# A change to a kernel

A Trainium2 kernel in Tile for eight cores. Each change is traced through the code before it is run; then its result is given, and at the end why.

## The inputs

From the reference program:

~~~python
kernel_name = 'mk_adaln_d1_jaxref_r8_5d3679'
~~~

The reference program's inputs, by name, type and shape, before any split over the cores:

~~~text
L0_attn_x: bfloat16 [4, 1024, 256]
L0_attn_ln1_w: bfloat16 [256]
L0_attn_in_proj_w: bfloat16 [4256, 256]
L0_attn_conv_w: bfloat16 [2176, 1, 4]
L0_attn_conv_b: bfloat16 [2176]
L0_attn_A_log: bfloat16 [32]
L0_attn_D_param: bfloat16 [32]
L0_attn_dt_bias: bfloat16 [32]
L0_attn_mnorm_w: bfloat16 [2048]
L0_attn_out_proj_w: bfloat16 [256, 2048]
L0_attn_ln2_w: bfloat16 [256]
L0_attn_mlp_in_w: bfloat16 [2048, 256]
L0_attn_mlp_out_w: bfloat16 [256, 1024]
L0_ffn_weight: bfloat16 [256, 256]
L0_ffn_rram_variation: bfloat16 [256, 256]
L0_c: bfloat16 [4, 256]
L0_wmod: bfloat16 [256, 1536]
~~~

## The kernel

This version passes the check below.

~~~python
import functools
from concourse import mybir
import concourse.bass as bass
from concourse.libnrt import (
    PhysicalAddress,
    get_dma_mask_from_physical,
    logical_to_physical_core_id,
    TRN2_NUM_CORES_PER_NODE,
)
from concourse.kernels.custom_comms.operand import DstId, remote_transfer
BF = mybir.dt.bfloat16
F32 = mybir.dt.float32
F16 = mybir.dt.float16
ALU = mybir.AluOpType
AF = mybir.ActivationFunctionType
AX = mybir.AxisListType
def input_shard_spec():
    ab = ("core_a", "core_b")
    return {
        "L0_attn_x": (ab, None, None),
        "L0_c": (ab, None),
        "L0_attn_A_log": ("hbm",),
        "L0_attn_D_param": ("hbm",),
        "L0_attn_dt_bias": ("hbm",),
        "L0_attn_mnorm_w": ("hbm",),
        "L0_attn_out_proj_w": (None, "hbm"),
    }
@functools.cache
def _phys(slot):
    return [
        logical_to_physical_core_id(lg, slot, trn_type="TRN2")
        for lg in range(TRN2_NUM_CORES_PER_NODE)
    ]
def _route(arm, rank_to):
    ph = _phys(arm.node_id_4 & 1)
    lg = ph.index(arm.pa.phys)
    dst = ph[lg - lg % 8 + rank_to]
    pa = PhysicalAddress.from_phys(dst)
    return DstId(rid=pa.rid, pnc=pa.pnc), get_dma_mask_from_physical(arm.pa.phys, dst)
def _mask_to(arm, rank_from, rank_to):
    ph = _phys(arm.node_id_4 & 1)
    lg = ph.index(arm.pa.phys)
    base = lg - lg % 8
    return get_dma_mask_from_physical(ph[base + rank_from], ph[base + rank_to])
def _rank(arm):
    ph = _phys(arm.node_id_4 & 1)
    return ph.index(arm.pa.phys) % 8
def kernel(tc, ins, outs):
    nc = tc.nc
    V, S, G, T = nc.vector, nc.scalar, nc.gpsimd, nc.tensor
    i_ = {k.replace("L0_attn_", "").replace("L0_ffn_", "").replace("L0_", ""): v for k, v in ins.items()}
    pid = nc.sync.partition_id()
    q = pid % 2
    from contextlib import ExitStack
    ENG = mybir.EngineType
    es = ExitStack()
    with es:
        es.enter_context(tc.manual_schedule(engines={ENG.PE, ENG.Activation, ENG.DVE, ENG.Pool, ENG.SP}))
        P = es.enter_context(tc.sbuf_pool(name="const", bufs=1))
        W1 = es.enter_context(tc.sbuf_pool(name="w1", bufs=1))
        W2 = es.enter_context(tc.sbuf_pool(name="w2", bufs=2))
        W4 = es.enter_context(tc.sbuf_pool(name="w4", bufs=7))
        XSP = es.enter_context(tc.sbuf_pool(name="xs", bufs=1))
        PG = es.enter_context(tc.psum_pool(name="pg", bufs=2))
        PX = es.enter_context(tc.psum_pool(name="px", bufs=3))
        PY = es.enter_context(tc.psum_pool(name="py", bufs=2))
        PD = es.enter_context(tc.psum_pool(name="pd", bufs=1))
        def pg(name="pg", dt=F32, n=512):
            return PG.tile([128, n], dt, name=name, tag="pg")
        BLK = [(0, 512), (512, 256), (768, 256)]
        NB = len(BLK)
        x = i_["x"]
        xT = XSP.tile([128, 2, 1024], BF, name="xT", tag="XS2")
        ipw = i_["in_proj_w"]
        wx = P.tile([128, 2, 1024], BF, name="wx")
        wz = P.tile([128, 2, 1024], BF, name="wz")
        wbc = P.tile([128, 2, 128], BF, name="wbc")
        wdt = P.tile([128, 2, 16], BF, name="wdt")
        wmod = XSP.tile([128, 2, 1536], BF, name="wmod", tag="XS3")
        wmv = i_["wmod"][:, :].rearrange("(k p) n -> p k n", p=128)
        hv = P.tile([16, 2], BF, name="hv")
        cw = P.tile([128, 9, 4], BF, name="cw")
        cb = P.tile([128, 9], BF, name="cb")
        cwd, cbd = i_["conv_w"], i_["conv_b"]
        wo = P.tile([128, 8, 256], BF, name="wo")
        wmi = P.tile([128, 2, 2048], BF, name="wmi")
        wmo = P.tile([128, 8, 256], BF, name="wmo")
        wf = W1.tile([128, 2, 256], BF, name="wf")
        wr = W1.tile([128, 2, 256], BF, name="wr")
        xown = [P.tile([128, 2, n // 2], BF, name="xown%d" % i) for i, (_, n) in enumerate(BLK)]
        hown = [P.tile([128, 2, n // 2], BF, name="hown%d" % i) for i, (_, n) in enumerate(BLK)]
        def vecload(name, src, cols, eng):
            t = P.tile([128, cols], BF, name=name)
            eng.dma_start(out=t[:], in_=src.rearrange("(k p) -> p k", p=128))
            return t
        nc.sync.dma_start_transpose(out=xT[:, :, 0:512], in_=x[0, 0:512, :])
        c_sb = vecload("c_sb", i_["c"][0, :], 2, nc.scalar)
        nc.scalar.dma_start(out=wmod[:, :, 0:512], in_=wmv[:, :, 0:512])
        nc.sync.dma_start_transpose(out=xT[:, :, 512:1024], in_=x[0, 512:1024, :])
        ln1 = vecload("ln1", i_["ln1_w"][:], 2, nc.scalar)
        nc.sync.dma_start_transpose(out=wbc[:], in_=ipw[4096:4224, :])
        nc.sync.dma_start_transpose(out=wdt[:], in_=ipw[bass.ds(q * 16 + 4224, 16), :])
        nc.scalar.dma_start(out=cw[:, 8, :], in_=cwd[2048:2176, :, :].rearrange("p o t -> p (o t)"))
        nc.scalar.dma_start(out=cb[:, 8:9], in_=cbd[2048:2176].unsqueeze(1))
        nc.sync.dma_start_transpose(out=wx[:], in_=ipw[bass.ds(q * 1024 + 2048, 1024), :])
        nc.sync.dma_start(out=hv[:, 0:1], in_=i_["A_log"][:].unsqueeze(1))
        nc.sync.dma_start(out=hv[:, 1:2], in_=i_["dt_bias"][:].unsqueeze(1))
        nc.sync.dma_start(
            out=cw[:, 0:8, :],
            in_=cwd[bass.ds(q * 1024, 1024), :, :].rearrange("(k p) o t -> p k (o t)", p=128),
        )
        nc.sync.dma_start(
            out=cb[:, 0:8], in_=cbd[bass.ds(q * 1024, 1024)].rearrange("(k p) -> p k", p=128)
        )
        nc.sync.dma_start_transpose(out=wz[:], in_=ipw[bass.ds(q * 1024, 1024), :])
        for i, (t0, n) in enumerate(BLK):
            nc.sync.dma_start(out=xown[i][:], in_=xT[:, :, bass.ds(q * (n // 2) + t0, n // 2)])
        S.preload_act_table_set("natural_log_exp_and_others")
        onesm = P.tile([128, 128], BF, name="onesm")
        V.memset(onesm[:], 1.0 / 256.0)
        epsc = P.tile([128, 2], F32, name="epsc")
        V.memset(epsc[:, 0:1], 1e-5)
        V.memset(epsc[:, 1:2], 1e-19)
        ident = P.tile([128, 128], BF, name="ident")
        V.memset(ident[:], 1.0)
        G.affine_select(
            out=ident[:], in_=ident[:], pattern=[[1, 128]], compare_op=ALU.is_equal,
            fill=0.0, base=0, channel_multiplier=-1,
        )
        cenm = P.tile([128, 2, 128], BF, name="cenm")
        V.memset(cenm[:, 0, :], -1.0 / 256.0)
        V.tensor_tensor(out=cenm[:, 1, :], in0=ident[:], in1=onesm[:], op=ALU.subtract)
        ones1 = P.tile([128, 128], BF, name="ones1")
        V.memset(ones1[:], 1.0)
        caus = P.tile([128, 64], F32, name="caus")
        G.memset(caus[:], 1.0)
        for hf in range(2):
            G.affine_select(
                out=caus[64 * hf : 64 * hf + 64, :], in_=caus[64 * hf : 64 * hf + 64, :],
                pattern=[[1, 64]], compare_op=ALU.is_ge, fill=0.0, base=0, channel_multiplier=-1,
            )
        rmask = P.tile([128, 8, 64], BF, name="rmask")
        G.memset(rmask[:], 1.0)
        G.memset(rmask[:, :, 0:1], 0.0)
        KL8 = P.tile([128, 8, 192], F16, name="KL8")
        MV8 = P.tile([128, 16, 8, 64], F16, name="MV8")
        dgz = nc.dram_tensor("dgz", [2, 16, 16, 16, 64], F16)
        KL = [KL8[:, 4 * g : 4 * g + 4, :] for g in range(2)]
        mk = P.tile([128, 64], F16, name="mk")
        mt = P.tile([128, 64], F16, name="mt")
        G.memset(mk[96:128, :], -20000.0)
        G.affine_select(out=mk[96:128, :], in_=mk[96:128, :], pattern=[[1, 64]], compare_op=ALU.is_ge,
                        fill=0.0, base=-2, channel_multiplier=-2)
        G.memset(mt[96:128, :], 1.0)
        G.affine_select(out=mt[96:128, :], in_=mt[96:128, :], pattern=[[1, 64]], compare_op=ALU.is_ge,
                        fill=0.0, base=0, channel_multiplier=-2)
        G.affine_select(out=mt[96:128, :], in_=mt[96:128, :], pattern=[[-1, 64]], compare_op=ALU.is_ge,
                        fill=0.0, base=1, channel_multiplier=2)
        G.memset(MV8[64:96, :, :, :].rearrange("p a b c -> p (a b c)").bitcast(F32), 0.0)
        for g in range(2):
            nc.sync.dma_start(
                out=dgz[:, :, :, 8 * g : 8 * g + 8, :].rearrange("r q h c t -> (r q) h c t"), in_=MV8[64:96, :, :, :]
            )
        for g in range(2):
            G.memset(KL[g].rearrange("p a b -> p (a b)").bitcast(F32), 0.0)
            G.memset(KL[g][64:96, :, :], 1.0)
            G.tensor_copy(out=KL[g][96:128, :, 64:128], in_=mk[96:128, :].unsqueeze(1).to_broadcast([32, 4, 64]))
        mhi = P.tile([128, 1], F32, name="mhi")
        mlo = P.tile([128, 1], F32, name="mlo")
        selr = P.tile([128, 16], F16, name="selr")
        idv = ident[:].rearrange("p (g e h) -> p g e h", e=2, h=16)
        V.tensor_reduce(out=mhi[:], in_=idv[:, :, 0, :], axis=AX.XY, op=ALU.add)
        V.tensor_reduce(out=mlo[:], in_=idv[:, :, 1, :], axis=AX.XY, op=ALU.add)
        V.tensor_reduce(
            out=selr[:], in_=ident[:].rearrange("p (g h) -> p h g", h=16), axis=AX.X, op=ALU.max
        )
        G.tensor_copy(out=MV8[0:64, :, 0, :], in_=selr[0:64, :].unsqueeze(2).to_broadcast([64, 16, 64]))
        G.tensor_copy(out=MV8[96:128, :, 0, :], in_=mt[96:128, :].unsqueeze(1).to_broadcast([32, 16, 64]))
        for r0, r1 in ((0, 64), (96, 128)):
            v = MV8[r0:r1, :, :, :].rearrange("p a b c -> p (a b c)").bitcast(F32).rearrange("p (a b c) -> p a b c", a=16, b=8)
            for c in range(1, 8):
                G.tensor_copy(out=v[:, :, c, :], in_=v[:, :, 0, :])
        xn = P.tile([128, 2, 1024], BF, name="xn")
        xTs = P.tile([128, 2, 4, 8, 2, 64], BF, name="xTs")
        BT = P.tile([128, 1024], BF, name="BT")
        GC = P.tile([128, 2, 1024], BF, name="GC")
        sz = P.tile([128, 8, 1024], BF, name="sz")
        mod = P.tile([128, 12], F32, name="mod")
        ca1 = P.tile([128, 2], F32, name="ca1")
        sc = P.tile([128, 2], BF, name="sc")
        cf = P.tile([128, 2], F32, name="cf")
        def modcols(j0, j1):
            mp = pg("mp")
            for j in range(j0, j1):
                for kt in range(2):
                    T.matmul(
                        mp[:, j : j + 1], lhsT=wmod[:, kt, 128 * j : 128 * j + 128],
                        rhs=sc[:, kt : kt + 1], start=(kt == 0), stop=(kt == 1),
                    )
            V.tensor_copy(out=mod[:, j0:j1], in_=mp[:, j0:j1])
        def f32vec(name, src, cols):
            t = P.tile([128, cols], F32, name=name)
            V.tensor_copy(out=t[:], in_=src)
            return t
        def rsqrt(out, src, scale):
            lv = W1.tile([128, src.shape[-1]], F32, name="lv", tag="lv")
            S.activation(out=lv[:], in_=src, func=AF.Ln, bias=epsc[:, 0:1], scale=scale)
            S.activation(out=out, in_=lv[:], func=AF.Exp, scale=-0.5)
        nrm = [{}, {}]
        def n1(b):
            d = nrm[b]
            tk = slice(512 * b, 512 * b + 512)
            mean = pg("mean")
            for kt in range(2):
                T.matmul(mean[:], lhsT=onesm[:], rhs=xT[:, kt, tk], start=(kt == 0), stop=(kt == 1))
            d["xc"] = xc = W2.tile([128, 2, 512], BF, name="xc", tag="dty")
            d["sq"] = sq = W1.tile([128, 2, 512], BF, name="sq", tag="s%d" % b)
            for kt in range(2):
                V.tensor_tensor(out=xc[:, kt, :], in0=xT[:, kt, tk], in1=mean[:], op=ALU.subtract)
                S.activation(out=sq[:, kt, :], in_=xc[:, kt, :], func=AF.Square)
        def n2(b):
            d = nrm[b]
            xc, sq = d["xc"], d["sq"]
            var = pg("var")
            for kt in range(2):
                T.matmul(var[:], lhsT=onesm[:], rhs=sq[:, kt, :], start=(kt == 0), stop=(kt == 1))
            rs = W2.tile([128, 512], BF, name="rs")
            rsqrt(rs[:], var[:], 1.0)
            V.tensor_tensor(out=xc[:], in0=xc[:], in1=rs[:].unsqueeze(1).to_broadcast([128, 2, 512]), op=ALU.mult)
        def n3(b):
            d = nrm[b]
            xc = d["xc"]
            d["sq2"] = sq2 = W1.tile([128, 2, 512], BF, name="sq2", tag="s%d" % (2 + b))
            d["hT"] = hT = W1.tile([128, 2, 512], BF, name="hT", tag="s%d" % (4 + b))
            for kt in range(2):
                V.tensor_scalar(
                    out=hT[:, kt, :], in0=xc[:, kt, :], scalar1=ca1[:, kt : kt + 1],
                    scalar2=mod[:, kt : kt + 1], op0=ALU.mult, op1=ALU.add,
                )
                S.activation(out=sq2[:, kt, :], in_=hT[:, kt, :], func=AF.Square)
        def n4(b):
            d = nrm[b]
            hT, sq2 = d["hT"], d["sq2"]
            tk = slice(512 * b, 512 * b + 512)
            var2 = pg("var2")
            for kt in range(2):
                T.matmul(var2[:], lhsT=onesm[:], rhs=sq2[:, kt, :], start=(kt == 0), stop=(kt == 1))
            rs2 = W2.tile([128, 512], BF, name="rs2", tag="rs")
            rsqrt(rs2[:], var2[:], 1.0)
            V.tensor_tensor(
                out=xn[:, :, tk], in0=hT[:], in1=rs2[:].unsqueeze(1).to_broadcast([128, 2, 512]), op=ALU.mult
            )
            for i, (t0, n) in enumerate(BLK):
                if t0 // 512 == b:
                    nc.sync.dma_start(out=hown[i][:], in_=hT[:, :, bass.ds(q * (n // 2) + t0 % 512, n // 2)])
        V.tensor_scalar(out=cf[:], in0=c_sb[:], scalar1=-1.0, scalar2=80.0, op0=ALU.mult, op1=ALU.min)
        S.activation(out=cf[:], in_=cf[:], func=AF.Exp)
        n1(0)
        n1(1)
        V.tensor_scalar(out=cf[:], in0=cf[:], scalar1=1.0, scalar2=None, op0=ALU.add)
        V.reciprocal(out=cf[:], in_=cf[:])
        V.tensor_tensor(out=sc[:], in0=cf[:], in1=c_sb[:], op=ALU.mult)
        modcols(0, 4)
        V.tensor_scalar(out=ca1[:], in0=mod[:, 2:4], scalar1=1.0, scalar2=None, op0=ALU.add)
        n2(0)
        n3(0)
        ln1f = f32vec("ln1f", ln1[:], 2)
        for w in (wbc, wdt):
            for kt in range(2):
                V.tensor_scalar(out=w[:, kt, :], in0=w[:, kt, :], scalar1=ln1f[:, kt : kt + 1], scalar2=None, op0=ALU.mult)
        wdt8 = P.tile([128, 2, 8, 16], BF, name="wdt8")
        V.tensor_copy(out=wdt8[:], in_=wdt[:].unsqueeze(2).to_broadcast([128, 2, 8, 16]))
        wB2 = P.tile([128, 2, 2, 64], BF, name="wB2")
        wC2 = P.tile([128, 2, 2, 64], BF, name="wC2")
        V.tensor_copy(out=wB2[:], in_=wbc[:, :, 0:64].unsqueeze(2).to_broadcast([128, 2, 2, 64]))
        V.tensor_copy(out=wC2[:], in_=wbc[:, :, 64:128].unsqueeze(2).to_broadcast([128, 2, 2, 64]))
        halo = P.tile([128, 10, 3], BF, name="halo")
        dW = P.tile([128, 10, 4, 128], BF, name="dW", tag="big")
        dup = P.tile([128, 2, 2, 64], BF, name="dup")
        sel16 = P.tile([16, 8, 16], BF, name="sel16")
        cvec = P.tile([128, 5], BF, name="cvec")
        bcf = P.tile([128, 12], F32, name="bcf")
        Alog, dtb = bcf[:, 10:11], bcf[:, 11:12]
        V.tensor_copy(out=dup[:, 0, :, :], in_=ident[:, 0:64].unsqueeze(1).to_broadcast([128, 2, 64]))
        V.tensor_copy(out=dup[:, 1, :, :], in_=ident[:, 64:128].unsqueeze(1).to_broadcast([128, 2, 64]))
        V.tensor_copy(out=sel16[:], in_=ident[0:16, 0:16].unsqueeze(1).to_broadcast([16, 8, 16]))
        V.tensor_copy(out=cvec[:, 0:4], in_=cw[:, 8, :])
        V.tensor_copy(out=cvec[:, 4:5], in_=cb[:, 8:9])
        vp = pg("vp")
        for i in range(2):
            T.matmul(vp[:, 5 * i : 5 * i + 5], lhsT=dup[:, i, :, :].rearrange("p a b -> p (a b)"), rhs=cvec[:], start=True, stop=True)
        T.matmul(vp[:, 10:12], lhsT=sel16[:].rearrange("p a b -> p (a b)"), rhs=hv[:], start=True, stop=True)
        V.tensor_copy(out=bcf[:], in_=vp[:, 0:12])
        cwf = f32vec("cwf", cw[:].rearrange("p a b -> p (a b)"), 36)
        cbf = f32vec("cbf", cb[:, 0:8], 8)
        def conv_w(k, t):
            return bcf[:, 5 * (k - 8) + t : 5 * (k - 8) + t + 1] if k >= 8 else cwf[:, 4 * k + t : 4 * k + t + 1]
        def conv_b(k):
            return bcf[:, 5 * (k - 8) + 4 : 5 * (k - 8) + 5] if k >= 8 else cbf[:, k : k + 1]
        def diag(k, eng=None):
            for t in range(4):
                (eng or V).tensor_scalar(out=dW[:, k, t, :], in0=ident[:], scalar1=conv_w(k, t), scalar2=None, op0=ALU.mult)
        diag(8)
        n4(0)
        n2(1)
        diag(9)
        n3(1)
        n4(1)
        Dv = P.tile([128, 8], BF, name="Dv")
        for e in range(2):
            nc.sync.dma_start(
                out=Dv[64 * e : 64 * e + 64, :],
                in_=i_["D_param"][:].rearrange("(k e) -> e k", e=2)[e : e + 1, :].to_broadcast([64, 8]),
            )
        nc.sync.dma_start(out=wmod[:, :, 512:1536], in_=wmv[:, :, 512:1536])
        mnw = vecload("mnw", i_["mnorm_w"][:], 8, nc.sync)
        ln2 = vecload("ln2", i_["ln2_w"][:], 2, nc.sync)
        nc.sync.dma_start_transpose(out=wo[:], in_=i_["out_proj_w"][:, :])
        nc.sync.dma_start_transpose(out=wmi[:], in_=i_["mlp_in_w"][:, :])
        nc.sync.dma_start_transpose(out=wmo[:], in_=i_["mlp_out_w"][:, :])
        nc.sync.dma_start_transpose(out=wf[:], in_=i_["weight"][:, :])
        nc.sync.dma_start_transpose(out=wr[:], in_=i_["rram_variation"][:, :])
        negA = P.tile([128, 1], F32, name="negA")
        cvn = [0]
        def cvt():
            cvn[0] += 1
            k = cvn[0] % 6
            if k < 3:
                return PX.tile([128, 512], F32, name="cv", tag="dps")
            if k < 5:
                return PY.tile([128, 512], F32, name="cv", tag="yp")
            return PD.tile([128, 512], F32, name="cv", tag="sp")
        def proj(lhs, tk, name):
            p = cvt() if name == "pZ" else pg(name)
            for kt in range(2):
                T.matmul(p[:], lhsT=lhs(kt), rhs=xn[:, kt, tk], start=(kt == 0), stop=(kt == 1))
            return p
        def pre(k, b):
            tk = slice(512 * b, 512 * b + 512)
            if k < 8:
                p = proj(lambda kt: wx[:, kt, 128 * k : 128 * k + 128], tk, "pX")
            else:
                w = wB2 if k == 8 else wC2
                p = proj(lambda kt: w[:, kt, :, :].rearrange("p a b -> p (a b)"), tk, "pB")
            U = W4.tile([128, 515], BF, name="U", tag="U")
            if b == 0:
                V.memset(U[:, 0:3], 0.0)
            else:
                V.tensor_copy(out=U[:, 0:3], in_=halo[:, k, :])
            V.tensor_copy(out=U[:, 3:515], in_=p[:])
            if b == 0:
                V.tensor_copy(out=halo[:, k, :], in_=U[:, 512:515])
            return U
        def conv(k, b, U):
            p = cvt()
            for t in range(4):
                T.matmul(p[:], lhsT=dW[:, k, t, :], rhs=U[:, t : t + 512], start=(t == 0), stop=(t == 3))
            tk = slice(512 * b, 512 * b + 512)
            if k < 8:
                S.activation(
                    out=xTs[:, b, k % 4, :, k // 4, :], in_=p[:].rearrange("p (c s) -> p c s", s=64),
                    func=AF.Silu, bias=conv_b(k),
                )
            elif k == 8:
                S.activation(out=BT[:, tk], in_=p[:], func=AF.Silu, bias=conv_b(8))
            else:
                S.activation(out=GC[64:128, 0, tk], in_=p[64:128, :], func=AF.Silu, bias=conv_b(9)[64:128, :])
                S.activation(out=GC[0:64, 1, tk], in_=p[0:64, :], func=AF.Silu, bias=conv_b(9)[0:64, :])
        def zpart(b, k):
            tk = slice(512 * b, 512 * b + 512)
            p = proj(lambda kt: wz[:, kt, 128 * k : 128 * k + 128], tk, "pZ")
            S.activation(out=sz[:, k, tk], in_=p[:], func=AF.Silu)
        XS = [None, None]
        def xtrans(b):
            XS[b] = [
                XSP.tile([128, 4, 8, 128], BF, name="XS%d" % (2 * b + a), tag="XS%d" % (2 * b + a)) for a in range(2)
            ]
            for a in range(2):
                nc.sync.dma_start_transpose(
                    out=XS[b][a][:].rearrange("p k c f -> p (k c) f"),
                    in_=xTs[:, b, :, :, :, :].rearrange("p k c a s -> p (k c a s)"),
                )
        dts = [{}, {}]
        def dt1(b):
            d = dts[b]
            tk = slice(512 * b, 512 * b + 512)
            dp = pg("dp")
            for kt in range(2):
                T.matmul(dp[:], lhsT=wdt8[:, kt, :, :].rearrange("p a b -> p (a b)"), rhs=xn[:, kt, tk], start=(kt == 0), stop=(kt == 1))
            d["y"] = y = W2.tile([128, 512], F32, name="dty", tag="dty")
            ay = W1.tile([128, 512], F32, name="day", tag="s%d" % b)
            S.activation(out=y[:], in_=dp[:], func=AF.Relu, bias=dtb)
            S.activation(out=ay[:], in_=dp[:], func=AF.Abs, bias=dtb)
            S.activation(out=ay[:], in_=ay[:], func=AF.Exp, scale=-1.0)
            S.activation(out=ay[:], in_=ay[:], func=AF.Ln, bias=1.0)
            G.tensor_tensor(out=y[:], in0=y[:], in1=ay[:], op=ALU.add)
            d["da"] = da = W1.tile([128, 512], F32, name="dda", tag="s%d" % (4 + b))
            G.tensor_scalar(out=da[:], in0=y[:], scalar1=negA[:], scalar2=-80.0, op0=ALU.mult, op1=ALU.max)
        def dt2(b):
            d = dts[b]
            y = d["y"]
            S.activation(out=y[32:64, :], in_=y[32:64, :], func=AF.Ln, bias=epsc[32:64, 1:2])
        def dt3(b):
            d = dts[b]
            y, da = d["y"], d["da"]
            cum = W1.tile([128, 512], F32, name="cum", tag="s%d" % (2 + b))
            V.tensor_tensor_scan(cum[:], rmask[:].rearrange("p a b -> p (a b)"), da[:], 0.0, op0=ALU.mult, op1=ALU.add)
            G.tensor_scalar(out=y[0:32, :], in0=cum[0:32, :], scalar1=-1.0, scalar2=None, op0=ALU.mult)
            G.tensor_copy(out=y[64:96, :], in_=cum[64:96, :])
            hi = W4.tile([128, 515], F16, name="hi", tag="U")
            G.tensor_copy(out=hi[0:96, 0:512], in_=y[0:96, :])
            G.tensor_tensor(out=y[0:96, :], in0=y[0:96, :], in1=hi[0:96, 0:512], op=ALU.subtract)
            G.tensor_scalar(out=y[0:96, :], in0=y[0:96, :], scalar1=mlo[0:96, :], scalar2=None, op0=ALU.mult)
            vt = P.tile([128, 512], F16, name="val%d" % b)
            d["v"] = vt
            d["hi"] = hi
            del hi
        def dt4(b):
            d = dts[b]
            vt, hi, y = d["v"], d["hi"], d["y"]
            V.scalar_tensor_tensor(out=vt[0:96, :], in0=hi[0:96, 0:512], scalar=mhi[0:96, :], in1=y[0:96, :], op0=ALU.mult, op1=ALU.add)
        def fill(g, n=1):
            vt = dts[g // 2]["v"]
            g2 = 4 * (g % 2)
            sl = slice(64 * g2, 64 * g2 + 256 * n)
            G.tensor_copy(out=KL8[0:64, g2 : g2 + 4 * n, 64:128], in_=vt[0:64, sl].rearrange("p (c s) -> p c s", s=64))
            for r in range(2):
                nc.sync.dma_start(
                    out=dgz[r, :, :, 4 * g : 4 * g + 4 * n, :].rearrange("q h c t -> (q h) c t")[0:256:17, :, :],
                    in_=vt[64 + 16 * r : 80 + 16 * r, sl].rearrange("p (c s) -> p c s", s=64),
                )
            nc.sync.dma_start(
                out=MV8[64:96, :, g2 : g2 + 4 * n, :],
                in_=dgz[:, :, :, 4 * g : 4 * g + 4 * n, :].rearrange("r q h c t -> (r q) h c t"),
            )
        Btok = P.tile([128, 16, 64], BF, name="Btok")
        def gpart(b):
            gps = pg("gps")
            bps = PG.tile([128, 8, 64], BF, name="bps", tag="pg")
            for c8 in range(8):
                c = 8 * b + c8
                ck = slice(64 * c, 64 * c + 64)
                for hf in range(2):
                    T.matmul(
                        gps[64 * hf : 64 * hf + 64, 64 * c8 : 64 * c8 + 64], lhsT=BT[0:64, ck], rhs=GC[0:64, 1, ck],
                        start=True, stop=True, skip_group_check=True,
                    )
            for c8 in range(8):
                c = 8 * b + c8
                ck = slice(64 * c, 64 * c + 64)
                for hf in range(2):
                    T.transpose(bps[64 * hf : 64 * hf + 64, c8, :], BT[0:64, ck], ident[0:64, 0:64])
            V.tensor_copy(out=Btok[:, 8 * b : 8 * b + 8, :], in_=bps[:])
            tk = slice(512 * b, 512 * b + 512)
            for hf in range(2):
                rows = slice(64 * hf, 64 * hf + 64)
                V.tensor_tensor(
                    out=GC[rows, hf, tk].rearrange("p (c s) -> p c s", s=64),
                    in0=gps[rows, :].rearrange("p (c s) -> p c s", s=64),
                    in1=caus[rows, :].unsqueeze(1).to_broadcast([64, 8, 64]), op=ALU.mult,
                )
        Dvf = P.tile([128, 8], F32, name="Dvf")
        dD = P.tile([128, 8, 128], BF, name="dD")
        ln2f = P.tile([128, 2], F32, name="ln2f")
        mnf = P.tile([128, 8], F32, name="mnf")
        cb1 = P.tile([128, 2], F32, name="cb1")
        ga = P.tile([128, 2], F32, name="ga")
        gt = P.tile([128, 2], F32, name="gt")
        scb = P.tile([128, 2, 128], BF, name="scb")
        gbr = P.tile([128, 256], F32, name="gbr")
        wfin = P.tile([128, 2, 256], BF, name="wfin")
        def guard(out, src, tmp):
            V.tensor_scalar(out=tmp, in0=src, scalar1=0.0, scalar2=2.0, op0=ALU.is_ge, op1=ALU.mult)
            V.scalar_tensor_tensor(out=out, in0=src, scalar=-1.0, in1=src, op0=ALU.mult, op1=ALU.max)
            V.tensor_scalar(out=out, in0=out, scalar1=0.25, scalar2=None, op0=ALU.max)
            V.scalar_tensor_tensor(out=out, in0=tmp, scalar=-1.0, in1=out, op0=ALU.add, op1=ALU.mult)
        def late(i):
            if i == 0:
                V.tensor_copy(out=Dvf[:], in_=Dv[:])
                V.tensor_copy(out=ln2f[:], in_=ln2[:])
                V.tensor_copy(out=mnf[:], in_=mnw[:])
                for k in range(4):
                    V.tensor_scalar(out=dD[:, k, :], in0=ident[:], scalar1=Dvf[:, k : k + 1], scalar2=None, op0=ALU.mult)
            elif i == 1:
                for k in range(4, 8):
                    V.tensor_scalar(out=dD[:, k, :], in0=ident[:], scalar1=Dvf[:, k : k + 1], scalar2=None, op0=ALU.mult)
            elif i == 3:
                modcols(4, 12)
                V.tensor_scalar(out=cb1[:], in0=mod[:, 8:10], scalar1=1.0, scalar2=None, op0=ALU.add)
                guard(ga[:], mod[:, 4:6], gt[:])
                V.tensor_copy(out=scb[:], in_=sc[:].unsqueeze(2).to_broadcast([128, 2, 128]))
            elif i == 4:
                gp = pg("gp")
                for kt in range(2):
                    T.matmul(gp[:, 0:256], lhsT=scb[:, kt, :], rhs=wmod[:, kt, 1280:1536], start=(kt == 0), stop=(kt == 1))
                gbt = W1.tile([128, 256], F32, name="gbt", tag="s0")
                gbs = W1.tile([128, 256], F32, name="gbs", tag="s1")
                V.tensor_copy(out=gbs[:], in_=gp[:, 0:256])
                guard(gbr[:], gbs[:], gbt[:])
            elif i == 5:
                for k in range(4):
                    V.tensor_scalar(out=wo[:, k, :], in0=wo[:, k, :], scalar1=mnf[:, k : k + 1], scalar2=None, op0=ALU.mult)
            elif i == 6:
                for k in range(4, 8):
                    V.tensor_scalar(out=wo[:, k, :], in0=wo[:, k, :], scalar1=mnf[:, k : k + 1], scalar2=None, op0=ALU.mult)
            elif i == 7:
                V.tensor_scalar(out=wmi[:, 0, :], in0=wmi[:, 0, :], scalar1=ln2f[:, 0:1], scalar2=None, op0=ALU.mult)
            elif i == 8:
                V.tensor_scalar(out=wmi[:, 1, :], in0=wmi[:, 1, :], scalar1=ln2f[:, 1:2], scalar2=None, op0=ALU.mult)
        def late_ffn():
            wq = W1.tile([128, 2, 256], F32, name="wq", tag="s4")
            wq2 = W1.tile([128, 2, 256], F32, name="wq2", tag="s5")
            G.tensor_scalar(out=wq[:], in0=wf[:], scalar1=0.2, scalar2=0.6, op0=ALU.is_gt, op1=ALU.mult)
            G.tensor_scalar(out=wq2[:], in0=wf[:], scalar1=-0.2, scalar2=-0.6, op0=ALU.is_lt, op1=ALU.mult)
            G.tensor_tensor(out=wq[:], in0=wq[:], in1=wq2[:], op=ALU.add)
            G.tensor_tensor(out=wq[:], in0=wq[:], in1=wr[:], op=ALU.add)
            return wq
        S.activation(out=negA[:], in_=Alog, func=AF.Exp)
        G.tensor_scalar(out=negA[:], in0=negA[:], scalar1=-1.0, scalar2=None, op0=ALU.mult)
        dt1(0)
        dt1(1)
        dt2(0)
        dt2(1)
        S.preload_act_table_set("silu_and_others")
        order = [8, 9, 0, 4, 1, 5, 2, 6, 3, 7]
        prev = None
        for kt in range(2):
            V.tensor_scalar(out=wx[:, kt, :], in0=wx[:, kt, :], scalar1=ln1f[:, kt : kt + 1], scalar2=None, op0=ALU.mult)
        for i, k in enumerate(order):
            cur = (k, 0, pre(k, 0))
            if i + 2 < len(order):
                diag(order[i + 2])
            if prev:
                conv(*prev)
            prev = cur
            if i == 4:
                dt3(0)
            if i == 6:
                dt3(1)
            if i == 9:
                dt4(0)
                fill(0, 2)
        conv(*prev)
        xtrans(0)
        for kt in range(2):
            V.tensor_scalar(out=wz[:, kt, :], in0=wz[:, kt, :], scalar1=ln1f[:, kt : kt + 1], scalar2=None, op0=ALU.mult)
        prev = None
        for i, k in enumerate(order):
            cur = (k, 1, pre(k, 1))
            if prev:
                conv(*prev)
            prev = cur
            if i == 2:
                dt4(1)
                wq = late_ffn()
            late(i)
        conv(*prev)
        xtrans(1)
        gpart(0)
        for k in range(8):
            zpart(0, k)
        V.scalar_tensor_tensor(
            out=wfin[:], in0=wq[:], scalar=0.5, in1=gbr[:].unsqueeze(1).to_broadcast([128, 2, 256]),
            op0=ALU.mult, op1=ALU.mult,
        )
        gpart(1)
        for k in range(8):
            zpart(1, k)
        hFs = [P.tile([128, 512], F32, name="hF%d" % i) for i in range(2)]
        hG = P.tile([128, 512], F32, name="hG")
        front = {}
        AX_AT = {0: (3,), 1: (4,), 2: (5,), 3: (6,), 4: (7, 8), 5: (9,), 6: (10,), 7: (11,), 8: (12, 13), 9: (14, 15)}
        HGV = (8, 9, 10)
        def f_decay(c):
            kl = KL[c // 4 % 2]
            E = W1.tile([128, 2, 512], BF, name="E", tag="s%d" % (c % 3))
            for a in range(2):
                dps = PX.tile([128, 512], F32, name="dps", tag="dps")
                lh = kl[:, c % 4, 64:192] if a == 0 else kl[:, c % 4, 0:128]
                T.matmul(
                    dps[:], lhsT=lh, rhs=MV8[:, 8 * a : 8 * a + 8, c % 8, :],
                    start=True, stop=True,
                )
                S.activation(out=E[:, a, :], in_=dps[:], func=AF.Exp)
            front[c] = {"E": E}
        aSs = P.tile([128, 16, 8], F32, name="aSs")
        dNs = P.tile([128, 16, 8], F32, name="dNs")
        aXs = {}
        def f_small(g, n=1):
            p = PX.tile([128, 2, 4 * n, 8], F32, name="small", tag="dps")
            for a in range(2):
                for c in range(4 * n):
                    cc = 4 * (g % 2) + c
                    lh = KL8[:, cc, 64:192] if a == 0 else KL8[:, cc, 0:128]
                    T.matmul(p[:, a, c, :], lhsT=lh, rhs=MV8[:, 8 * a : 8 * a + 8, cc, 63], start=True, stop=True)
            for a in range(2):
                for t, so in ((aSs, 64 * a), (dNs, 64 - 64 * a)):
                    S.activation(out=t[so : so + 64, 4 * g : 4 * g + 4 * n, :], in_=p[so : so + 64, a, :, :], func=AF.Exp)
        def f_mask(c):
            d = front[c]
            ck = slice(64 * c, 64 * c + 64)
            d["M"] = M = W1.tile([128, 2, 8, 64], BF, name="M", tag="s%d" % (3 + c % 2))
            V.tensor_tensor(
                out=M[:], in0=d["E"][:].rearrange("p a (j t) -> p a j t", t=64),
                in1=GC[:, :, ck].unsqueeze(2).to_broadcast([128, 2, 8, 64]), op=ALU.mult,
            )
        def f_scale(c):
            if c < 15:
                b, c8 = divmod(c, 8)
                aXs[c] = W4.tile([128, 515], BF, name="aX", tag="U")
                aX = aXs[c][:, 0:512].rearrange("p (a b) -> p a b", b=64)
                G.tensor_tensor(
                    out=aX.rearrange("p (k e) f -> p k e f", e=2),
                    in0=XS[b][0][:, :, c8, :].rearrange("p k (e f) -> p k e f", e=2),
                    in1=aSs[:, c, :].rearrange("p (k e) -> p k e", e=2).unsqueeze(3).to_broadcast([128, 4, 2, 64]), op=ALU.mult,
                )
        def chunk_back(c):
            b, c8 = divmod(c, 8)
            d = front.pop(c)
            M, dN = d["M"], dNs[:, c, :]
            ck = slice(64 * c, 64 * c + 64)
            if c < 15:
                aXt = aXs.pop(c)
                aX = aXt[:, 0:512].rearrange("p (a b) -> p a b", b=64)
                sp = PD.tile([128, 512], F32, name="sp", tag="sp")
                T.matmul(sp[64:128, :], lhsT=Btok[0:64, c, :], rhs=aX[0:64, :, :].rearrange("p a b -> p (a b)"), start=True, stop=True)
                T.matmul(sp[0:64, :], lhsT=Btok[64:128, c, :], rhs=aX[64:128, :, :].rearrange("p a b -> p (a b)"), start=True, stop=True)
                hF = hFs[c % 2]
                if c > 0:
                    (V if c in HGV else G).tensor_tensor(
                        out=hG[:].rearrange("p (j f) -> p j f", f=64), in0=hFs[1 - c % 2][:].rearrange("p (j f) -> p j f", f=64),
                        in1=dN.unsqueeze(2).to_broadcast([128, 8, 64]), op=ALU.mult,
                    )
                for ca in AX_AT.get(c, ()):
                    f_scale(ca)
                if c > 0:
                    V.tensor_tensor(out=hF[:], in0=hG[:], in1=sp[:], op=ALU.add)
                else:
                    V.tensor_copy(out=hF[:], in_=sp[:])
                nb, n8 = divmod(c + 1, 8)
                hv4 = hF[:].rearrange("p (k f) -> p k f", f=128)
                S.activation(out=XS[nb][0][64:128, :, n8, :], in_=hv4[64:128], func=AF.Copy)
                S.activation(out=XS[nb][1][0:64, :, n8, :], in_=hv4[0:64], func=AF.Copy)
            yp = PY.tile([128, 8, 64], F32, name="yp", tag="yp")
            for k in range(8):
                T.matmul(yp[:, k, :], lhsT=dD[:, k, :], rhs=xTs[:, b, k % 4, c8, k // 4, :], start=(k == 0), stop=False, skip_group_check=True)
            for k in range(8):
                a, jj = divmod(k, 4)
                for e in range(2):
                    j = 2 * jj + e
                    T.matmul(
                        yp[64 * e : 64 * e + 64, k, :], lhsT=XS[b][a][:, jj, c8, 64 * e : 64 * e + 64], rhs=M[:, a, j, :],
                        start=False, stop=True, skip_group_check=True,
                    )
            d["yp"] = yp
            return yp
        gd = P.tile([64, 1024], BF, name="gd")
        def chunk_out(c, yp):
            b, c8 = divmod(c, 8)
            ck = slice(64 * c, 64 * c + 64)
            V.tensor_tensor(out=sz[:, :, ck], in0=yp[:], in1=sz[:, :, ck], op=ALU.mult)
        def chunk_sq(c):
            ck = slice(64 * c, 64 * c + 64)
            p = pg("gram")
            for k in range(8):
                T.matmul(p[0:64, 0:64], lhsT=sz[:, k, ck], rhs=sz[:, k, ck], start=(k == 0), stop=(k == 7))
            V.tensor_tensor(out=gd[:, ck], in0=p[0:64, 0:64], in1=ident[0:64, 0:64], op=ALU.mult)
        st = [P.tile([128, 2, 3, n // 2], BF, name="st%d" % i) for i, (_, n) in enumerate(BLK)]
        rv = [P.tile([128, 3, n // 2], BF, name="rv%d" % i) for i, (_, n) in enumerate(BLK)]
        own = [P.tile([128, 3, n // 2], BF, name="own%d" % i) for i, (_, n) in enumerate(BLK)]
        fin = [P.tile([128, n // 256, 256], BF, name="fin%d" % i) for i, (_, n) in enumerate(BLK)]
        gat = [nc.dram_tensor("gat%d" % i, [8, n // 256, 128, 256], BF) for i, (_, n) in enumerate(BLK)]
        pos = {}
        def out_o(i, o, h=None):
            t0, n = BLK[i]
            if h != 1:
                pos[i, o] = pg("po")
            p = pos[i, o]
            for k in range(8) if h is None else range(4 * h, 4 * h + 4):
                T.matmul(p[:, 0:n], lhsT=wo[:, k, 128 * o : 128 * o + 128], rhs=sz[:, k, t0 : t0 + n], start=(k == 0), stop=(k == 7))
            if h != 0:
                S.activation(out=st[i][:, :, o, :], in_=p[:, 0:n].rearrange("p (u t) -> p u t", u=2), func=AF.Copy)
        def out_ss(i):
            t0, n = BLK[i]
            p = pg("pss")
            T.matmul(p[:, 0:n], lhsT=ones1[0:64, :], rhs=gd[:, t0 : t0 + n], start=True, stop=True)
            V.tensor_copy(out=st[i][:, :, 2, :], in_=p[:, 0:n].rearrange("p (u t) -> p u t", u=2))
        def exchange(i):
            sem = coll.sems[i]
            for arm in tc.SwitchCoreId([ENG.Pool], n=512):
                r = _rank(arm)
                dst, mask = _route(arm, r ^ 1)
                coll.remote_dma_fused(
                    [remote_transfer(dst_ids=[dst], dma_engine_mask=mask, remote_sem=sem.sem,
                                     src=st[i][:, 1 - r % 2, :, :], dst=rv[i][:])]
                )
                coll.wait_inc(sem, bin(_mask_to(arm, r ^ 1, r)).count("1"), acquire=[rv[i][:]])
            nc.sync.dma_start(out=own[i][:], in_=st[i][:, bass.ds(q, 1), :, :].squeeze(1))
        def mm2(p, lhs, rhs, n):
            for kt in range(n):
                T.matmul(p, lhsT=lhs(kt), rhs=rhs(kt), start=(kt == 0), stop=(kt == n - 1))
        def alloc(i):
            flats = [
                XSP.tile([128, 4096], BF, name="pb%d_%d" % (i, t), tag="XS%d" % t) for t in ((0, 1), (2,), (3,))[i]
            ]
            known = {}
            pos = [0]
            def get(name, dt, *shape):
                if name not in known:
                    n = 1
                    for k in shape:
                        n *= k
                    n *= 2 if dt == F32 else 1
                    if pos[0] % 4096 + n > 4096:
                        pos[0] += 4096 - pos[0] % 4096
                    known[name] = flats[pos[0] // 4096][:, pos[0] % 4096 : pos[0] % 4096 + n]
                    pos[0] += n
                v = known[name]
                v = v.bitcast(F32) if dt == F32 else v
                return v.rearrange("p (a b) -> p a b", a=shape[0]) if len(shape) == 2 else v
            return get
        def post(i):
            m = BLK[i][1] // 2
            al = alloc(i)
            tot = al("tot", BF, 3, m)
            V.tensor_tensor(out=tot[:], in0=own[i][:], in1=rv[i][:], op=ALU.add)
            rsm = al("rsm", BF, m)
            rsqrt(rsm[:], tot[:, 2, :], 1.0 / 2048.0)
            yield
            xr = al("xr", BF, 2, m)
            V.tensor_tensor(out=xr[:], in0=tot[:, 0:2, :], in1=rsm[:].unsqueeze(1).to_broadcast([128, 2, m]), op=ALU.mult)
            V.tensor_tensor(out=xr[:], in0=xr[:], in1=hown[i][:], op=ALU.add)
            sq = al("sqp", BF, 2, m)
            S.activation(out=sq[:], in_=xr[:], func=AF.Square)
            yield
            p = pg("pv")
            mm2(p[:, 0:m], lambda k: onesm[:], lambda k: sq[:, k, :], 2)
            rsx = al("rsx", BF, m)
            rsqrt(rsx[:], p[:, 0:m], 1.0)
            xn2 = al("xn2", BF, 2, m)
            V.tensor_tensor(out=xn2[:], in0=xr[:], in1=rsx[:].unsqueeze(1).to_broadcast([128, 2, m]), op=ALU.mult)
            yield
            hg = al("hg", BF, 8, m)
            w = 512 // m
            gt_ = {}
            def gmm(k0):
                if i == 1:
                    p1 = PX.tile([128, 512], F32, name="pgate", tag="dps")
                    p2 = PX.tile([128, 512], F32, name="pup", tag="dps") if k0 == 0 else PD.tile([128, 512], F32, name="pup", tag="sp")
                elif i == 2 and k0 == 0:
                    p1 = PY.tile([128, 512], F32, name="pgate", tag="yp")
                    p2 = PY.tile([128, 512], F32, name="pup", tag="yp")
                else:
                    p1 = pg("pgate")
                    p2 = PX.tile([128, 512], F32, name="pup", tag="dps") if i == 0 else pg("pup")
                for k in range(k0, k0 + w):
                    sl = slice(m * (k - k0), m * (k - k0) + m)
                    mm2(p1[:, sl], lambda kt: wmi[:, kt, 128 * k : 128 * k + 128], lambda kt: xn2[:, kt, :], 2)
                for k in range(k0, k0 + w):
                    sl = slice(m * (k - k0), m * (k - k0) + m)
                    mm2(p2[:, sl], lambda kt: wmi[:, kt, 1024 + 128 * k : 1024 + 128 * k + 128], lambda kt: xn2[:, kt, :], 2)
                gt_[k0] = (p1, p2)
            def gact(k0):
                p1, p2 = gt_.pop(k0)
                sg = W2.tile([128, 512], BF, name="sg", tag="sg")
                S.activation(out=sg[:], in_=p1[:], func=AF.Silu)
                V.tensor_tensor(out=hg[:, k0 : k0 + w, :].rearrange("p a b -> p (a b)"), in0=p2[:], in1=sg[:], op=ALU.mult)
            xg = al("xg", BF, 2, m)
            for o in range(2):
                V.scalar_tensor_tensor(
                    out=xg[:, o, :], in0=xr[:, o, :], scalar=ga[:, o : o + 1], in1=xown[i][:, o, :],
                    op0=ALU.mult, op1=ALU.add,
                )
            if i == 1:
                gmm(0)
                gmm(4)
                yield
                gact(0)
                gact(4)
                yield
            else:
                for k0 in range(0, 8, w):
                    gmm(k0)
                    gact(k0)
                    if w == 4 or k0 % 4 == 2:
                        yield
            x1 = al("x1", BF, 2, m)
            p = pg("pmo")
            for o in range(2):
                mm2(p[:, m * o : m * o + m], lambda k: wmo[:, k, 128 * o : 128 * o + 128], lambda k: hg[:, k, :], 8)
            for o in range(2):
                V.scalar_tensor_tensor(
                    out=x1[:, o, :], in0=p[:, m * o : m * o + m], scalar=ga[:, o : o + 1], in1=xg[:, o, :],
                    op0=ALU.mult, op1=ALU.add,
                )
            yield
            pc = PY.tile([128, 2, m], F32, name="pc", tag="yp")
            for o in range(2):
                for kt in range(2):
                    T.matmul(pc[:, o, :], lhsT=cenm[:, int(o == kt), :], rhs=x1[:, kt, :], start=(kt == 0), stop=(kt == 1))
            sq = al("sqp", BF, 2, m)
            S.activation(out=sq[:], in_=pc[:], func=AF.Square)
            yield
            p = pg("pvar")
            mm2(p[:, 0:m], lambda k: onesm[:], lambda k: sq[:, k, :], 2)
            rsl = al("rsm", BF, m)
            rsqrt(rsl[:], p[:, 0:m], 1.0)
            h2 = al("h2", BF, 2, m)
            V.tensor_tensor(out=h2[:], in0=pc[:], in1=rsl[:].unsqueeze(1).to_broadcast([128, 2, m]), op=ALU.mult)
            yield
            for kt in range(2):
                V.tensor_scalar(
                    out=h2[:, kt, :], in0=h2[:, kt, :], scalar1=cb1[:, kt : kt + 1],
                    scalar2=mod[:, 6 + kt : 7 + kt], op0=ALU.mult, op1=ALU.add,
                )
            lt = al("lt", BF, 2, m)
            V.tensor_scalar(out=lt[:], in0=h2[:], scalar1=-0.33, scalar2=None, op0=ALU.is_lt)
            V.scalar_tensor_tensor(out=lt[:], in0=h2[:], scalar=0.33, in1=lt[:], op0=ALU.is_gt, op1=ALU.subtract)
            yield
            p = pg("pf")
            nt = m // 128
            for tt in range(nt):
                o = p[:, 256 * tt : 256 * tt + 256]
                for kt in range(2):
                    T.matmul(o[:, 128 * kt : 128 * kt + 128], lhsT=x1[:, kt, 128 * tt : 128 * tt + 128], rhs=ident[:], start=(tt == 0 and kt == 0), stop=False, skip_group_check=True)
                for kt in range(2):
                    T.matmul(o, lhsT=lt[:, kt, 128 * tt : 128 * tt + 128], rhs=wfin[:, kt, :], start=False, stop=(kt == 1), skip_group_check=True)
            V.tensor_copy(out=fin[i][:], in_=p[:, 0 : 256 * nt].rearrange("p (a b) -> p a b", a=nt))
        def gather(i):
            t0, n = BLK[i]
            nt = n // 256
            sem = coll.sems[NB + i]
            od = outs[0]
            nc.scalar.dma_start(out=gat[i][0, :, :, :].rearrange("t p d -> p t d"), in_=fin[i][:])
            for arm in tc.SwitchCoreId([ENG.Pool, ENG.SP], n=512):
                r = _rank(arm)
                if r:
                    dst, mask = _route(arm, 0)
                    for tt in range(nt):
                        coll.remote_dma_fused(
                            [remote_transfer(dst_ids=[dst], dma_engine_mask=mask, remote_sem=sem.sem,
                                             src=fin[i][:, tt, :], dst=gat[i][r, tt, :, :])]
                        )
                    continue
                cnt = nt * sum(bin(_mask_to(arm, k, 0)).count("1") for k in range(1, 8))
                coll.wait_inc(sem, cnt, acquire=[gat[i][:, :, :, :]])
                nc.sync.dma_start(
                    out=od[:, t0 : t0 + n, :],
                    in_=gat[i][:, :, :, :].rearrange("(b u) t p d -> b (u t p) d", u=2),
                )
        S.preload_act_table_set("natural_log_exp_and_others")
        f_small(0, 2)
        f_decay(0)
        f_mask(0)
        for c in range(3):
            f_scale(c)
        for a, rows in ((0, slice(64, 128)), (1, slice(0, 64))):
            V.memset(XS[0][a][rows, :, 0, :], 0.0)
        f_decay(1)
        coll = es.enter_context(
            tc.collective(
                replica_groups=[list(range(8))],
                shared_outs=[t[:] for t in rv] + [g[:, :, :, :] for g in gat], sems=2 * NB,
            )
        )
        gens = {}
        def step(i):
            if i not in gens:
                gens[i] = post(i)
            next(gens[i], None)
        def warm(n):
            p = PY.tile([128, 512], F32, name="warm", tag="yp")
            for _ in range(n):
                T.matmul(p[:], lhsT=ident[:], rhs=xn[:, 0, 0:512], start=True, stop=True)
        def after(c):
            if c == 1:
                fill(2)
            elif c == 3:
                f_small(2)
            elif c == 5:
                fill(3)
            elif c == 7:
                f_small(3)
            elif c == 8:
                out_o(0, 0)
            elif c == 9:
                out_ss(0)
                out_o(0, 1)
                exchange(0)
            elif c == 11:
                step(0)
            elif c == 12:
                out_ss(1)
                out_o(1, 0)
                step(0)
            elif c == 13:
                out_o(1, 1)
                step(0)
                S.preload_act_table_set("silu_and_others")
            elif c == 14:
                step(0)
            elif c == 15:
                exchange(1)
                step(0)
                chunk_sq(15)
        for c in range(16):
            if c + 2 < 16:
                f_decay(c + 2)
            yp = chunk_back(c)
            if c + 1 < 16:
                f_mask(c + 1)
            if c > 0:
                chunk_sq(c - 1)
            chunk_out(c, yp)
            after(c)
        SL, LN = "silu_and_others", "natural_log_exp_and_others"
        out_ss(2)
        out_o(2, 0)
        out_o(2, 1)
        exchange(2)
        for op in "0 0 L 1 0 1 0 1 1 0 g0 2 w 2 w 2 S 1 2 2 2 1 2 L 2 1 2 1 2 g2 1 1 g1".split():
            if op in "SL":
                S.preload_act_table_set(SL if op == "S" else LN)
            elif op == "w":
                warm(4)
            elif op[0] == "g":
                gather(int(op[1]))
            else:
                step(int(op))
~~~

## The check

Each version is built for the chip and then run in the instruction-level simulator with its race detector on. The run must end, and the outputs must be finite and agree with the reference within bounds. A version can fail by a data race, a semaphore race, a deadlock, NaN or inf, wrong values, a read of memory that it has not written, or a refusal by the build. The simulator fills memory that was never written with NaN and refuses most reads of bytes that still belong to an earlier tile. Tile gives a tile its slot at its first write; tiles of one tag take their slots in the order in which the code first writes them, while other ready work may be reordered; a deadlock over slots is found when the kernel is built.

## Change 1, to the kernel above

~~~diff
--- before.py
+++ after.py
@@ -737,6 +737,7 @@
             mm2(p[:, 0:m], lambda k: onesm[:], lambda k: sq[:, k, :], 2)
             rsx = al("rsx", BF, m)
             rsqrt(rsx[:], p[:, 0:m], 1.0)
+            yield
             xn2 = al("xn2", BF, 2, m)
             V.tensor_tensor(out=xn2[:], in0=xr[:], in1=rsx[:].unsqueeze(1).to_broadcast([128, 2, m]), op=ALU.mult)
             yield
@@ -896,12 +897,11 @@
             elif c == 13:
                 out_o(1, 1)
                 step(0)
-                S.preload_act_table_set("silu_and_others")
             elif c == 14:
                 step(0)
+                S.preload_act_table_set("silu_and_others")
             elif c == 15:
                 exchange(1)
-                step(0)
                 chunk_sq(15)
         for c in range(16):
             if c + 2 < 16:
@@ -918,7 +918,7 @@
         out_o(2, 0)
         out_o(2, 1)
         exchange(2)
-        for op in "0 0 L 1 0 1 0 1 1 0 g0 2 w 2 w 2 S 1 2 2 2 1 2 L 2 1 2 1 2 g2 1 1 g1".split():
+        for op in "0 0 L 1 0 1 0 2 1 1 0 2 1 0 2 w 2 0 g0 S 1 2 2 2 1 L w 2 1 w 2 w 1 2 2 g2 1 1 g1".split():
             if op in "SL":
                 S.preload_act_table_set(SL if op == "S" else LN)
             elif op == "w":
~~~

### Trace

1. The hunks.
   - Hunk 1 adds a `yield` in `post` between `rsqrt(rsx...)` and `xn2`. It touches the `pv` tile (tag `pg`) and the step count.
   - Hunk 2 moves the `silu_and_others` preload from after(13) to after(14) and drops `step(0)` from after(15).
   - Hunk 3 reorders the final list: `step` calls, three extra or moved `w` (tag `yp`, `bufs=2`), the preloads, and `gather`.

2. Segments per generator after the new `yield`: 1 `rsm`; 2 `sqp`; 3 `pv`/`rsx`; 4 `xn2`; 5 and 6 gates; 7 `pmo`/`x1`; 8 `pc` and its Square; 9 `pvar`, `rsl`, `h2`; 10 `lt`; 11 `pf`/`fin`. For i=0, `w = 2` and yields fall at k0=2 and k0=6; for i=2, `w = 4` and yields fall at k0=0 and 4; for i=1 there are two explicit yields. All three have 11 segments.

3. Does every generator finish before its `gather`? Block 0 takes 4 steps in after(11..14), then 7 zeros before `g0`: 11. Block 2 takes 4 before `S` and 7 after it, the last just before `g2`: 11. Block 1 takes 5 before `S` and 6 after, the last before `g1`: 11. Each `fin[i]` is written before its send.

4. Does the new `yield` leave `pv` live? `rsqrt(rsx[:], p[:, 0:m], 1.0)` is its only reader and stands before the `yield`. `rsx` lives in the named flat, not in a rotating slot, so xn2 reads its own bytes.

5. Activation tables. Block 0 segment 3 (Ln, Exp) runs in after(13), where `f_decay(15)` has already been emitted. Segment 4 has no activation, so the preload after it serves segments 5 and 6, the first two list entries. `L` then covers 1 seg1, 2 seg1, 1 seg3, 0 seg9 and 2 seg3; `S` covers 1 seg6, 2 seg5 and 2 seg6; the second `L` covers both seg9. Each function meets its set.

6. Tag `dps`. Block 1 segment 5 takes three `dps` tiles and `sp`, read in segment 6. Between them come 0 seg10, 2 seg3, `w`, 2 seg4, 0 seg11, `g0` and `S`. These use `pg` and `yp` only, so no fourth `dps` is asked for.

7. Tag `yp`, first stretch. 0 seg8 writes `pc`; 0 seg9 reads it. Between are 2 seg1, 1 seg3 and 1 seg4, none on `yp`. The first `w` comes after 0 seg9. 2 seg5 takes two `yp` tiles, and `gact(0)` reads both in the same segment. That stretch drains.

8. Tag `yp`, after the second `L`. The list reads `L w 2 1 w 2 w 1 2 2`. Steps already taken are 7 by block 2 (4 plus `2 2 2`) and 7 by block 1 (5 plus two). So `w` writes a warm tile with no later use; `2` is seg8 and takes `pc` of block 2; `1` is seg8 and takes `pc` of block 1. Both `yp` slots now hold a `pc`.

9. Is either `pc` finished when the next `w` comes? After seg8 each has been read only by `S.activation(out=sq[:], in_=pc[:], func=AF.Square)`. The second read is in seg9: `V.tensor_tensor(out=h2[:], in0=pc[:], in1=rsl[:]...)`. Both seg9 steps come later in the list. `warm` asks for `PY.tile(... tag="yp")`, a third tile against `bufs=2`, so its first matmul must wait for a `pc` release.

10. Following that wait: block 2's `h2` needs `rsl`, which comes from `rsqrt(rsl[:], p[:, 0:m], 1.0)`, which needs the `pvar` matmuls `mm2(p[:, 0:m], lambda k: onesm[:], ...)`. Those are tensor instructions emitted after the four warm matmuls. `tc.manual_schedule` names `ENG.PE`, so the tensor queue keeps the code's order. The warm matmul waits for `h2`; `h2` waits for `pvar`; `pvar` sits behind the warm matmul. Block 1's `pc` offers no escape, since its `pvar` is later still. The cycle is closed.

11. Could another bank serve? `pg` 2, `px` 3, `py` 2, `pd` 1 make all eight banks, and the tag rotates only within its own two. The `w` after 2 seg9 would meet one live `pc` and is not the first problem. Each gather still follows its `fin`, so nothing earlier fails.

12. Weighing: step counts, tables, `dps` and `pg` close; the `w` between the seg8 and seg9 steps asks for a third `yp` slot while both are held by tiles whose last reader depends on later tensor work. This holds on every schedule that keeps tensor order. The forecast is a slot deadlock found when the kernel is built.

Verdict before the run: it deadlocks (chance of passing: 4 in 100).

### Result

The version deadlocked.

~~~text
concourse.bass_interp.DeadlockException: Deadlock detected!
Tile warm_6334 (needed by I-6335, InstMatmult from kernel.py::875) is waiting for a slot of tag 'yp' of pool 'py' (bufs=2); all of that tag's slots are held by pc_6322, pc_6328.
If the tiles on a line above must be live at the same time, raise bufs= for their tag or give some of them another tag.
Core 0, ins I-6336, InstMatmult from kernel.py::875 deadlocked waiting for instruction I-6335, InstMatmult from kernel.py::875 to start in instruction I-6336
Core 0, ins I-6337, InstMatmult from kernel.py::875 deadlocked waiting for instruction I-6336, InstMatmult from kernel.py::875 to start in instruction I-6337
Core 0, ins I-6340, InstMatmult from kernel.py::701 deadlocked waiting for instruction I-6338, InstMatmult from kernel.py::875 to start in instruction I-6340
Core 0, ins I-6341, InstMatmult from kernel.py::701 deadlocked waiting for instruction I-6340, InstMatmult from kernel.py::701 to start in instruction I-6341
Core 0, ins I-6343, InstActivation from kernel.py::207 deadlocked waiting for instruction I-6341, InstMatmult from kernel.py::701 to complete in instruction I-6343
Core 0, ins I-6344, InstActivation from kernel.py::208 deadlocked waiting for instruction I-6343, InstActivation from kernel.py::207 to complete in instruction I-6344
Core 0, ins I-6345, InstTensorTensor from kernel.py::810 deadlocked waiting for instruction I-6344, InstActivation from kernel.py::208 to complete in instruction I-6345
Core 0, ins I-6347, InstMatmult from kernel.py::875 deadlocked waiting for instruction I-6341, InstMatmult from kernel.py::701 to start in instruction I-6347
Core 0, ins I-6347, InstMatmult from kernel.py::875 deadlocked waiting for instruction I-6335, InstMat
~~~

## Trying a fix

Steps 8 to 10 of the trace found this fault. Tag `yp` (`bufs=2`) is held by pc_6322 and pc_6328; warm_6334 is the third tile, first written by I-6335. The `pvar` matmuls I-6340 and I-6341 wait behind it, then line 207, line 208 and `h2` I-6345. The last line is cut. That `w` belongs before block 1's `pc`.

~~~diff
--- before.py
+++ after.py
@@ -919,5 +919,5 @@
         out_o(2, 1)
         exchange(2)
-        for op in "0 0 L 1 0 1 0 2 1 1 0 2 1 0 2 w 2 0 g0 S 1 2 2 2 1 L w 2 1 w 2 w 1 2 2 g2 1 1 g1".split():
+        for op in "0 0 L 1 0 1 0 2 1 1 0 2 1 0 2 w 2 0 g0 S 1 2 2 2 1 L w 2 w 1 2 w 1 2 2 g2 1 1 g1".split():
             if op in "SL":
                 S.preload_act_table_set(SL if op == "S" else LN)
~~~

The moved `w` meets one live `pc` and a finished warm tile, so it reuses the latter's slot, and block 1's `pc` follows it. The last `w` waits only for block 2's `h2`, whose `pvar` matmuls precede it on the tensor queue. Step counts, table loads and gathers stay as they were. The risk left is a race or a second fault past the first stop; none is visible in the order of `dps`, `sp` or `pg`. Chance of passing: 92 in 100.

The patched version passed the check.

The run confirms the reordered list in the simulator, not on a chip: no cycle of waits or race was found. The patch cures the fault: `w` is now first written while only block 2's `pc` is live. It keeps all four `w` of the change and gives up only one position, the filler matmuls between block 1's segment 8 and block 2's segment 9. The last `w` passed where it stood.

## Why change 1 failed

The rule is slot counting, from the code and the message: a new tile of a tag needs a slot whose holder has had its last use, and that use must not depend on work queued behind the new tile. Before the change both `w` stood after `g0`. Block 0 had then finished, and blocks 1 and 2 had not reached the segment that writes `pc` (the seventh before the added `yield`), so no `pc` was live.

On a chip. The build stops while the instructions are being ordered, so no program exists and nothing reaches a chip.

The trace in hindsight. The forecast was right, and by the true cause. Steps 8 to 10 decided it, and they hold.

The recount gives the same numbers: 11 segments, 4 plus 7 steps for block 0, 4 plus 7 for block 2, 5 plus 6 for block 1, and 7 steps by each of blocks 1 and 2 before the `2 1` in front of the failing `w`. One count in step 1 is false: the new list holds four `w` against two in the old one, none in its old place, not three extra or moved. The forecast does not rest on it.

Step 10 took tensor order from the name `tc.manual_schedule`, whose meaning is not printed; the message settles it, since I-6340 waits for I-6338 to start. Step 11 was right about the `w` after block 2's segment 9: the patched version keeps it there, beside one live `pc`, and passes. The trace named no second fault, and the run of the patched version showed none.

To carry over. When filler matmuls are moved between steps of interleaved generators, count the live tiles of the filler's tag at that position. If they hold every slot, check that the last use of at least one of them depends on no work queued behind the filler.
